# A change to a kernel

A Trainium2 kernel in Tile for eight cores. Each change is traced through the code before it is run; then its result is given, and at the end why.

## The inputs

From the reference program:

~~~python
kernel_name = 'mk_decoder_postln_d1_seqx_r8_25d5a0'
~~~

The reference program's inputs, by name, type and shape, before any split over the cores:

~~~text
x: bfloat16 [32, 128, 128]
ctx_1024: bfloat16 [32, 128, 128]
L0_attn_Wq: bfloat16 [128, 128]
L0_attn_bq: bfloat16 [128]
L0_attn_Wk: bfloat16 [128, 128]
L0_attn_bk: bfloat16 [128]
L0_attn_Wv: bfloat16 [128, 128]
L0_attn_bv: bfloat16 [128]
L0_xattn_Wq: bfloat16 [128, 128]
L0_xattn_Wk: bfloat16 [128, 128]
L0_xattn_Wv: bfloat16 [128, 128]
L0_xattn_Wo: bfloat16 [128, 128]
L0_ffn_gate_w: bfloat16 [8, 128]
L0_ffn_gate_b: bfloat16 [8]
L0_ffn_w1: bfloat16 [8, 128, 256]
L0_ffn_b1: bfloat16 [8, 256]
L0_ffn_w2: bfloat16 [8, 256, 128]
L0_ffn_b2: bfloat16 [8, 128]
~~~

## The kernel

This version passes the check below.

~~~python
import functools
from concourse import bass, mybir
from concourse.kernels.custom_comms.operand import DstId, remote_transfer
from concourse.libnrt import PhysicalAddress, get_dma_mask_from_physical, logical_to_physical_core_id
BF = mybir.dt.bfloat16
F32 = mybir.dt.float32
AF = mybir.ActivationFunctionType
OP = mybir.AluOpType
AX = mybir.AxisListType
PSUM = bass.MemoryType.PSUM
def input_shard_spec():
    ax = ("core_a", "core_b", "hbm")
    return {"x": (ax, None, None), "ctx_1024": (ax, None, None)}
@functools.cache
def route(arm_phys, logical, node):
    rank = logical % 8
    dst = logical_to_physical_core_id(logical - rank, node, trn_type="TRN2")
    return rank, PhysicalAddress.from_phys(dst), get_dma_mask_from_physical(arm_phys, dst)
class Bank:
    def __init__(self, shape, dt=F32):
        self.shape, self.dt, self.tile, self.users, self.first = shape, dt, None, [], None
    def __getitem__(self, k):
        return self.tile[k]
class Op:
    def __init__(self, engs, fn, deps, banks, cat):
        self.engs, self.fn, self.deps, self.banks, self.cat = engs, fn, deps, banks, cat
        self.succ, self.prio, self.eng, self.start, self.end = [], 0.0, None, None, None
LAT = {"PE": 200.0, "ACT": 190.0, "DVE": 130.0, "POOL": 110.0}
class Planner:
    def __init__(self, banks):
        self.ops, self.writers, self.avail, self.nbanks, self.boost = [], {}, {}, banks, 0.0
    def ready_at(self, key, t):
        self.avail[key] = t
    def op(self, engs, fn, r=(), w=(), cat=None):
        deps, at, banks = [], 0.0, []
        for k in r:
            deps += self.writers.get(k, [])
            at = max(at, self.avail.get(k, 0.0))
            assert k in self.writers or k in self.avail, k
        o = Op(engs, fn, deps, [k for k in dict.fromkeys((*r, *w)) if isinstance(k, Bank)], cat)
        o.at, o.boost = at, self.boost
        for d in deps:
            d.succ.append(o)
        for k in w:
            self.writers.setdefault(k, []).append(o)
        for b in o.banks:
            b.users.append(o)
            b.first = b.first or o
        self.ops.append(o)
        return o
    def lat(self, d, eng):
        if d.eng == eng:
            return 0.0 if eng == "PE" else 130.0
        return LAT[d.eng]
    def plan(self, caps):
        for o in reversed(self.ops):
            c = min(o.engs.values())
            o.prio = c + max([s.prio + LAT[next(iter(o.engs))] for s in o.succ], default=0.0)
        for o in self.ops:
            o.prio += o.boost
        free = {e: 0.0 for e in LAT}
        todo, done, live, cats = list(self.ops), [], 0, {}
        left = {}
        freed = []
        while todo:
            best = None
            for o in todo:
                if any(d.end is None for d in o.deps):
                    continue
                new = [b for b in o.banks if b.first is o]
                t0 = o.at
                if new:
                    if live + len(new) > self.nbanks:
                        continue
                    if o.cat in caps and cats.get(o.cat, 0) + len(new) > caps[o.cat]:
                        continue
                for e, c in o.engs.items():
                    t = max([free[e], t0] + [d.end + self.lat(d, e) for d in o.deps] + [b.free_at for b in new if hasattr(b, "free_at")])
                    key = (t, -o.prio) if len(o.engs) == 1 else (t + 0.5 * c, -o.prio)
                    if best is None or key[0] < best[0] - 1e-9 or (abs(key[0] - best[0]) <= 40.0 and o.prio > best[2].prio):
                        best = (key[0], t, o, e, c)
            if best is None:
                raise RuntimeError("no bank free: " + str([(o.cat, [len(b.users) for b in o.banks]) for o in todo[:6]]))
            _, t, o, e, c = best
            for p in todo:
                if p is o or e not in p.engs or p.prio <= o.prio + c or (len(p.engs) > 1 and len(o.engs) > 1):
                    continue
                if any(d.end is None for d in p.deps) or any(b.first is p for b in p.banks):
                    continue
                tp = max([free[e], p.at] + [d.end + self.lat(d, e) for d in p.deps])
                if tp < t + self.look * c:
                    t, o, c = tp, p, p.engs[e]
            o.eng, o.start, o.end = e, t, t + c
            free[e] = o.end
            todo.remove(o)
            done.append(o)
            for b in o.banks:
                if b.first is o:
                    live += 1
                    cats[o.cat] = cats.get(o.cat, 0) + 1
                    b.cat = o.cat
                if all(u.end is not None for u in b.users):
                    live -= 1
                    cats[b.cat] -= 1
        self.span = max(o.end for o in done)
        order = sorted(done, key=lambda o: (o.start, done.index(o)))
        out, t = [], 700.0
        pe = [o for o in order if o.eng == "PE"]
        pads = {}
        for o in pe:
            pads[o] = int(max(0.0, o.start - t - 60.0) // (self.pad if t > 4000.0 else 220.0))
            t = o.end
        return [(o, pads.get(o, 0)) for o in order]
def kernel(tc, ins, outs):
    nc = tc.nc
    out = outs[0]
    SC = 8.0 ** -0.5
    LIMIT = (60.0 / SC) ** 2 / 128.0
    with (
        tc.tile_pool(name="sb", bufs=1) as sb,
        tc.tile_pool(name="ps", bufs=7, space=PSUM) as psp,
        tc.tile_pool(name="jp", bufs=1, space=PSUM) as jp,
    ):
        nc.scalar.preload_act_table_set("natural_log_exp_and_others")
        cnt = [0]
        def T(shape, dt, name):
            cnt[0] += 1
            return sb.tile(shape, dt, name="%s_%d" % (name, cnt[0]))
        x = T([128, 2, 2, 128], BF, "x")
        w1s = T([128, 3, 128], BF, "w1s")
        bias1 = T([1, 3, 128], BF, "bias1")
        ctx = T([128, 4, 128], BF, "ctx")
        w2s = T([128, 4, 128], BF, "w2s")
        gw = T([8, 128], BF, "gw")
        b1n = T([16, 128], BF, "b1n")
        gb = T([1, 8], BF, "gb")
        b2 = T([8, 128], BF, "b2")
        w1 = T([128, 8, 256], BF, "w1")
        w2 = T([128, 8, 2, 128], BF, "w2")
        def row(ap):
            return ap.rearrange("(o d) -> o d", o=1)
        nc.sync.dma_start(x[:].rearrange("p t j d -> p t (j d)"), ins["x"].rearrange("(t b) (p j) d -> (b p) t (j d)", t=2, j=2))
        nc.scalar.dma_start(w1s[:, 1, :], ins["L0_attn_Wk"][:, :])
        nc.sync.dma_start(w1s[:, 0, :], ins["L0_attn_Wq"][:, :])
        nc.scalar.dma_start(w1s[:, 2, :], ins["L0_attn_Wv"][:, :])
        nc.sync.dma_start(w2s[:, 1, :], ins["L0_xattn_Wk"][:, :])
        nc.scalar.dma_start(w2s[:, 0, :], ins["L0_xattn_Wq"][:, :])
        nc.sync.dma_start(w2s[:, 2, :], ins["L0_xattn_Wv"][:, :])
        nc.scalar.dma_start(w2s[:, 3, :], ins["L0_xattn_Wo"][:, :])
        nc.sync.dma_start(ctx[:], ins["ctx_1024"].rearrange("b s d -> s b d"))
        nc.sync.dma_start(w1[:], ins["L0_ffn_w1"].rearrange("e d h -> d e h"))
        nc.sync.dma_start(w2[:], ins["L0_ffn_w2"].rearrange("e (t p) o -> p e t o", p=128))
        idf = T([128, 128], F32, "idf")
        nc.gpsimd.memset(idf[:], 0.0)
        nc.gpsimd.affine_select(out=idf[:], in_=idf[:], compare_op=OP.not_equal, fill=1.0, base=0, pattern=[[-1, 128]], channel_multiplier=1)
        for i, n in ((1, "bk"), (0, "bq"), (2, "bv")):
            nc.gpsimd.dma_start(bias1[:, i, :], row(ins["L0_attn_" + n][:]))
        nc.gpsimd.dma_start(gw[:], ins["L0_ffn_gate_w"][:, :])
        nc.gpsimd.dma_start(b1n[:], ins["L0_ffn_b1"].rearrange("e (t p) -> (e t) p", p=128))
        nc.gpsimd.dma_start(gb[:], row(ins["L0_ffn_gate_b"][:]))
        nc.gpsimd.dma_start(b2[:], ins["L0_ffn_b2"][:, :])
        idb0 = T([128, 256], BF, "idb0")
        nc.vector.memset(idb0[:], 0.0)
        ones = T([1, 128], BF, "ones")
        nc.vector.memset(ones[:], 1.0)
        eps = T([128, 1], F32, "eps")
        nc.vector.memset(eps[:], 1e-5)
        idb = T([128, 128], BF, "idb")
        nc.vector.tensor_copy(idb[:], idf[:])
        hm = T([128, 4], F32, "hm")
        nc.vector.tensor_reduce(out=hm[:], in_=idf[:].rearrange("p (g h d) -> p h g d", g=4, h=4), axis=AX.XY, op=OP.add)
        hif = T([128, 16], F32, "hif")
        hi = T([128, 16], BF, "hi")
        bm = T([128, 128], BF, "bm")
        ones2 = T([128, 128], BF, "ones2")
        nc.vector.memset(ones2[:], 1.0)
        onef = T([128, 128], F32, "onef")
        nc.vector.memset(onef[:], 1.0)
        va = T([128, 4, 16, 9], BF, "va")
        nc.vector.memset(va[:], 1.0)
        cm = T([128, 2, 64], BF, "cm")
        nc.gpsimd.memset(cm[:], 1.0)
        nc.gpsimd.affine_select(out=cm[:], in_=cm[:], compare_op=OP.is_ge, fill=0.0, base=0, pattern=[[1, 2], [2, 64]], channel_multiplier=-1)
        every = T([128, 2, 8, 256], BF, "every")
        nc.gpsimd.memset(every[:], 0.0)
        P = Planner(7)
        P.pad, P.look = 132.0, 0.6
        junk = jp.tile([128, 256], F32, name="junk")
        cur = [P]
        def op(*a, **k):
            return cur[0].op(*a, **k)
        for k, t in (("x", 2800), ("w1s", 3900), ("bias1", 4300), ("ctx", 5500), ("w2s", 5100), ("gw", 5200), ("b1n", 5700),
                     ("gb", 7500), ("b2", 7500), ("w1", 7400), ("w2", 10300), ("const", 1500), ("cm", 9000)):
            P.ready_at(k, float(t))
        flex = {"ACT": 264.0, "DVE": 331.0}
        def bank(shape, dt=F32):
            return Bank(shape, dt)
        def copy(e, dst, src, scale=None):
            if e == "ACT":
                if scale is None:
                    nc.scalar.copy(dst, src)
                else:
                    nc.scalar.activation(dst, src, AF.Copy, scale=scale)
            elif scale is None:
                nc.vector.tensor_copy(dst, src)
            else:
                nc.vector.tensor_scalar(out=dst, in0=src, scalar1=scale, scalar2=None, op0=OP.mult)
        def layernorm(src, sk, dst, dk, tg):
            st, mv = T([128, 2, 6], F32, "st"), T([128, 2, 2], F32, "mv")
            lv, rs = T([128, 2], F32, "lv"), T([128, 2], F32, "rs")
            for j in range(2):
                op({"DVE": 198.0}, lambda e, j=j: nc.vector.bn_stats(out=st[:, j, :], in_=src()[:, j, :]), [sk], [(tg, "st", j)])
            for j in range(2):
                op({"DVE": 76.0}, lambda e, j=j: nc.vector.bn_aggr(out=mv[:, j, :], in_=st[:, j, :]), [(tg, "st", j)], [(tg, "mv")])
            op({"ACT": 188.0}, lambda e: nc.scalar.activation(lv[:], mv[:, :, 1], AF.Ln, bias=eps[:]), [(tg, "mv")], [(tg, "lv")])
            op({"ACT": 95.0}, lambda e: nc.scalar.activation(rs[:], lv[:], AF.Exp, scale=-0.5), [(tg, "lv")], [(tg, "rs")])
            for j in range(2):
                op({"DVE": 319.0}, lambda e, j=j: nc.vector.tensor_scalar(out=dst(j), in0=src()[:, j, :], scalar1=mv[:, j, 0:1], scalar2=rs[:, j:j + 1], op0=OP.subtract, op1=OP.mult),
                   [(tg, "rs"), (tg, "mv"), sk], [(dk, j)])
        def mm(o, l, r, start, stop):
            nc.tensor.matmul(o, l, r, start=start, stop=stop, skip_group_check=True)
        half = [slice(64 * b, 64 * b + 64) for b in range(2)]
        x1 = T([128, 2, 2, 128], F32, "x1")
        x2 = T([128, 2, 2, 128], F32, "x2")
        x2T = T([128, 2, 256], BF, "x2T")
        x2L = T([128, 2, 256], BF, "x2L")
        qT = T([128, 2, 256], BF, "qT")
        kT = T([128, 512], BF, "kT")
        kBD = T([128, 4, 512], BF, "kBD")
        wT = T([128, 4, 128], BF, "wT")
        cT = T([128, 4, 128], BF, "cT")
        gT = T([128, 8], BF, "gT")
        b1T = T([128, 16], F32, "b1T")
        g8 = T([128, 2, 2, 8], F32, "g8")
        g8T = T([8, 2, 2, 128], BF, "g8T")
        y = [T([128, 2, 128], BF, "y") for _ in range(2)]
        def stage1(t):
            xT, ek, eq, kn, kv, qn = (T([128, 2, 128], BF, n) for n in ("xT", "ek", "eq", "kn", "kv", "qn"))
            kl, eqT, H = T([128, 128], BF, "kl"), T([128, 2, 128], BF, "eqT"), T([128, 2, 128], BF, "H")
            mx, sm, rc = (T([128, 2, 2], F32, n) for n in ("mx", "sm", "rc"))
            bx = bank([128, 2, 128], BF)
            def f(e):
                for j in range(2):
                    nc.tensor.transpose(bx[:, j, :], x[:, t, j, :], idb[:])
            op({"PE": 135.0}, f, ["x", "const"], [bx])
            op({"DVE": 198.0, "ACT": 264.0}, lambda e: copy(e, xT[:], bx[:]), [bx], [("xT", t)])
            bq = [bank([128, 3, 128]) for _ in range(2)]
            for j in range(2):
                q = bq[j]
                op({"PE": 215.0}, lambda e, q=q, j=j: mm(q[:].rearrange("p i d -> p (i d)"), xT[:, j, :], w1s[:].rearrange("p i d -> p (i d)"), True, False), [("xT", t), "w1s"], [q], "q")
                op({"PE": 215.0}, lambda e, q=q: mm(q[:].rearrange("p i d -> p (i d)"), ones[:], bias1[:].rearrange("o i d -> o (i d)"), False, True), ["bias1", "const", q], [q])
                op({"DVE": 331.0}, lambda e, q=q, j=j: nc.vector.tensor_reduce(out=mx[:, j, :], in_=q[:, 0:2, :], axis=AX.X, op=OP.max, negate=True), [q], [("mx", t, j)])
            for i, d, n in ((1, ek, "ek"), (0, eq, "eq")):
                for j in range(2):
                    op({"ACT": 344.0}, lambda e, i=i, j=j, d=d: nc.scalar.activation(d[:, j, :], bq[j][:, i, :], AF.Exp, bias=mx[:, j, i:i + 1], accum_out=sm[:, j, i:i + 1]),
                       [bq[j], ("mx", t, j)], [(n, t, j), ("sm", t, i)])
                op({"DVE": 81.0}, lambda e, i=i: nc.vector.reciprocal(rc[:, :, i], sm[:, :, i]), [("sm", t, i)], [("rc", t, i)])
            for j in range(2):
                op({"DVE": 163.0}, lambda e, j=j: nc.vector.tensor_scalar(out=kn[:, j, :], in0=ek[:, j, :], scalar1=rc[:, j, 1:2], scalar2=None, op0=OP.mult), [("ek", t, j), ("rc", t, 1)], [("kn", t)])
            op({"DVE": 135.0}, lambda e: nc.vector.tensor_tensor(out=kl[:], in0=kn[:, 0, :], in1=kn[:, 1, :], op=OP.add), [("kn", t)], [("kl", t)])
            for j in range(2):
                op({"DVE": 263.0}, lambda e, j=j: nc.vector.scalar_tensor_tensor(out=kv[:, j, :], in0=ek[:, j, :], scalar=rc[:, j, 1:2], in1=bq[j][:, 2, :], op0=OP.mult, op1=OP.mult),
                   [("ek", t, j), ("rc", t, 1), bq[j]], [("kv", t)])
                op({"DVE": 163.0}, lambda e, j=j: nc.vector.tensor_scalar(out=qn[:, j, :], in0=eq[:, j, :], scalar1=rc[:, j, 0:1], scalar2=None, op0=OP.mult), [("eq", t, j), ("rc", t, 0)], [("qn", t)])
            MG = [T([128, 2, 128], BF, "MG") for _ in range(2)]
            bh = bank([128, 2, 128])
            for b, s in enumerate(half):
                q = bank([128, 2, 128])
                op({"PE": 68.0}, lambda e, q=q, s=s: mm(q[:, 0, :], kl[s, :], kl[s, :], True, False), [("kl", t)], [q])
                def f(e, q=q, s=s):
                    for j in range(2):
                        mm(q[:, 1, :], kn[s, j, :], kv[s, j, :], False, j == 1)
                op({"PE": 135.0}, f, [("kn", t), ("kv", t), q], [q])
                op(flex, lambda e, q=q, b=b: copy(e, MG[b][:], q[:]), [q], [("MG", t, b)])
                op({"PE": 68.0}, lambda e, b=b: mm(bh[:, b, :], MG[b][:, 0, :], MG[b][:, 1, :], True, True), [("MG", t, b)], [bh])
            be = bank([128, 2, 128], BF)
            def f(e):
                for j in range(2):
                    nc.tensor.transpose(be[:, j, :], qn[:, j, :], idb[:])
            op({"PE": 135.0}, f, [("qn", t)], [be])
            op({"DVE": 198.0, "ACT": 264.0}, lambda e: copy(e, eqT[:], be[:]), [be], [("eqT", t)])
            op(flex, lambda e: copy(e, H[:], bh[:], 0.25), [bh], [("H", t)])
            po = bank([128, 2, 128])
            op({"PE": 133.0}, lambda e: mm(po[:].rearrange("p j d -> p (j d)"), idb[:], x[:, t].rearrange("p j d -> p (j d)"), True, False), ["x", "const", ("MG", t, 1)], [po])
            def f(e):
                for j in range(2):
                    for b, s in enumerate(half):
                        mm(po[s, j, :], eqT[:, j, s], H[:, b, :], False, j == 1)
            op({"PE": 170.0}, f, [("eqT", t), ("H", t), po], [po])
            layernorm(lambda: po, po, lambda j: x1[:, t, j, :], ("x1", t), ("a", t))
            bt = bank([128, 2, 128])
            for j in range(2):
                op({"PE": 135.0}, lambda e, j=j: nc.tensor.transpose(bt[:, j, :], x1[:, t, j, :], idf[:]), [(("x1", t), j)], [bt])
            x1T = T([128, 2, 2, 64], BF, "x1T")
            op(flex, lambda e: copy(e, x1T[:].rearrange("p b j q -> p j b q"), bt[:].rearrange("p j (b q) -> p j b q", b=2)), [bt], [("x1T", t)])
            bb = bank([128, 256])
            op({"PE": 133.0}, lambda e: mm(bb[:], wT[:, 0, :], x1T[:].rearrange("p b j q -> p (b j q)"), True, True), [("x1T", t), "wT"], [bb])
            op(flex, lambda e: copy(e, qT[:, t], bb[:]), [bb], [("qT", t)])
        def context():
            bw, bc = bank([128, 4, 128], BF), bank([128, 4, 128], BF)
            def f(e):
                for i in range(4):
                    nc.tensor.transpose(bw[:, i, :], w2s[:, i, :], idb[:])
            op({"PE": 268.0}, f, ["w2s", "const"], [bw])
            op({"ACT": 478.0, "DVE": 331.0}, lambda e: copy(e, wT[:], bw[:]), [bw], ["wT"])
            def f(e):
                for i in range(4):
                    nc.tensor.transpose(bc[:, i, :], ctx[:, i, :], idb[:])
            op({"PE": 268.0}, f, ["ctx", "const"], [bc])
            op({"ACT": 478.0, "DVE": 331.0}, lambda e: copy(e, cT[:], bc[:]), [bc], ["cT"])
            bk, bv, bs = bank([128, 512]), bank([128, 4, 128]), bank([128, 32], BF)
            op({"PE": 263.0}, lambda e: mm(bk[:], wT[:, 1, :], cT[:].rearrange("p b s -> p (b s)"), True, True), ["wT", "cT"], [bk])
            op({"ACT": 478.0}, lambda e: copy(e, kT[:], bk[:]), [bk], ["kT"])
            for t in range(2):
                for h in range(4):
                    sl = slice(256 * t, 256 * t + 256)
                    op({"DVE": 196.0}, lambda e, h=h, sl=sl: nc.vector.tensor_scalar(out=kBD[:, h, sl], in0=kT[:, sl], scalar1=hm[:, h:h + 1], scalar2=None, op0=OP.mult), ["kT"], [("kBD", t)])
            def f(e):
                for b in range(4):
                    mm(bv[:, b, :], cT[:, b, :], wT[:, 2, :], True, True)
            op({"PE": 268.0}, f, ["wT", "cT"], [bv])
            op({"ACT": 478.0}, lambda e: copy(e, va[:, :, :, 0:8].rearrange("p b h d -> p (b h) d"), bv[:].rearrange("p b (h d) -> p (b h) d", d=8)), [bv], ["va"])
            def f(e):
                nc.tensor.transpose(bs[:, 0:8], gw[:], idb[:8, :8])
                nc.tensor.transpose(bs[:, 8:24], b1n[:], idb[:16, :16])
            op({"PE": 80.0}, f, ["gw", "b1n", "const"], [bs])
            def f(e):
                copy(e, gT[:], bs[:, 0:8])
                copy(e, b1T[:], bs[:, 8:24])
            op({"ACT": 125.0, "DVE": 150.0}, f, [bs], ["gT", "b1T"])
        def check():
            bg, bt_, bu, bc = bank([128, 128]), bank([128, 512]), bank([128, 64]), bank([128, 1])
            gr, u, vmax, over = T([128, 128], BF, "gr"), T([128, 512], BF, "u"), T([128, 1], F32, "vmax"), T([128, 1], F32, "over")
            op({"DVE": 85.0}, lambda e: nc.vector.tensor_reduce(out=hif[:], in_=idf[:].rearrange("p (h d) -> p h d", d=8), axis=AX.X, op=OP.add), ["const"], ["hif"])
            op({"POOL": 300.0}, lambda e: nc.gpsimd.tensor_copy(bm[:].rearrange("p (h d) -> p h d", d=8), hif[:].unsqueeze(2).to_broadcast([128, 16, 8])), ["hif"], ["bm"])
            op({"POOL": 120.0}, lambda e: nc.gpsimd.tensor_copy(hi[:], hif[:]), ["hif"], ["hi"])
            op({"PE": 68.0}, lambda e: mm(bg[:], wT[:, 0, :], wT[:, 0, :], True, True), ["wT"], [bg])
            op({"DVE": 263.0}, lambda e: nc.vector.tensor_tensor(out=gr[:], in0=bg[:], in1=bm[:], op=OP.mult), [bg, "bm"], ["gr"])
            op({"PE": 263.0}, lambda e: mm(bt_[:], gr[:], kT[:], True, True), ["gr", "kT"], [bt_])
            op({"DVE": 658.0}, lambda e: nc.vector.tensor_tensor(out=u[:], in0=bt_[:], in1=kT[:], op=OP.mult), [bt_, "kT"], ["u"])
            def f(e):
                for b in range(4):
                    mm(bu[:, 16 * b:16 * b + 16], u[:, 128 * b:128 * b + 128], hi[:], True, True)
            op({"PE": 200.0}, f, ["u", "hi"], [bu])
            op({"DVE": 140.0}, lambda e: nc.vector.tensor_reduce(out=vmax[:], in_=bu[:], axis=AX.X, op=OP.max), [bu], ["vmax"])
            op({"DVE": 75.0}, lambda e: nc.vector.tensor_scalar(out=over[:], in0=vmax[:], scalar1=LIMIT, scalar2=None, op0=OP.is_gt), ["vmax"], ["over"])
            op({"PE": 120.0}, lambda e: mm(bc[:], onef[:], over[:], True, True), ["over", "const"], [bc])
            op({"DVE": 75.0}, lambda e: nc.vector.tensor_copy(flag[:], bc[:]), [bc], ["flag"])
            op({"POOL": 100.0}, share, ["flag"], ["flags"])
            op({"DVE": 75.0}, lambda e: nc.vector.tensor_reduce(out=most[:], in_=flags[:], axis=AX.XY, op=OP.max), ["flags", (("y", 0), 0)], ["most"])
            op({"DVE": 75.0}, lambda e: nc.vector.tensor_copy(seen[:], most[:]), ["most"], ["seen"])
        flag = T([128, 1], F32, "flag")
        flags = T([128, 8, 1], F32, "flags")
        most = T([128, 1], F32, "most")
        seen = T([128, 1], mybir.dt.int32, "seen")
        def share(e):
            cc.remote_dma_broadcast_einops(flags[:], flag[:], remote_sem=cc.sems[2], repeat="R p f -> S p R f")
            cc.wait_inc(cc.sems[2], 16, acquire=[flags[:]])
        def masks():
            mk, mq = T([128, 128], BF, "mk"), T([128, 128], BF, "mq")
            bt = bank([128, 128], BF)
            cmv = cm[:].rearrange("p j q -> p (j q)")
            op({"DVE": 135.0}, lambda e: nc.vector.tensor_scalar(out=mk[:], in0=cmv, scalar1=1.0, scalar2=1e9, op0=OP.subtract, op1=OP.mult), ["cm"], ["mk"])
            op({"PE": 68.0}, lambda e: nc.tensor.transpose(bt[:], cmv, idb[:]), ["cm", "const"], [bt])
            op({"DVE": 135.0}, lambda e: nc.vector.tensor_scalar(out=mq[:], in0=bt[:], scalar1=1.0, scalar2=1e9, op0=OP.subtract, op1=OP.mult), [bt], ["mq"])
            return mk, mq
        def attend_max(t, b, mk, mq, pav):
            bb = 2 * t + b
            cs = slice(128 * bb, 128 * bb + 128)
            qv = lambda s: qT[s, t, 128 * b:128 * b + 128]
            nm, dg = T([128, 16], F32, "nm"), T([128, 16, 128], BF, "dg")
            for G in range(4):
                s = slice(32 * G, 32 * G + 32)
                q = bank([128, 4, 128])
                def f(e, q=q, s=s):
                    mm(q[:], idb[:], mq[:].unsqueeze(1).to_broadcast([128, 4, 128]), True, False)
                    mm(q[:], qv(s), kBD[s, :, cs], False, True)
                op({"PE": 500.0}, f, ["mq", ("kBD", t), ("qT", t)], [q])
                op({"DVE": 598.0}, lambda e, q=q, G=G: nc.vector.tensor_reduce(out=nm[:, 4 * G:4 * G + 4], in_=q[:], axis=AX.X, op=OP.max, negate=True), [q], [("nm", bb)])
            op({"POOL": 3000.0}, lambda e: nc.gpsimd.tensor_tensor(out=dg[:], in0=idf[:].unsqueeze(1).to_broadcast([128, 16, 128]), in1=nm[:].unsqueeze(2).to_broadcast([128, 16, 128]), op=OP.mult), [("nm", bb)], [("dg", bb)])
            for G in range(4):
                s = slice(32 * G, 32 * G + 32)
                q = bank([128, 4, 128])
                at = T([128, 4, 128], BF, "at")
                def f(e, q=q, s=s, G=G):
                    mm(q[:], idb[:], mk[:].unsqueeze(1).to_broadcast([128, 4, 128]), True, False)
                    for h in range(4):
                        mm(q[:, h, :], kBD[s, h, cs], qv(s), False, False)
                    mm(q[:], ones2[:], dg[:, 4 * G:4 * G + 4, :], False, True)
                op({"PE": 800.0}, f, ["mk", ("dg", bb), ("kBD", t), ("qT", t)], [q])
                op({"ACT": 478.0}, lambda e, at=at, q=q: nc.scalar.activation(at[:], q[:], AF.Exp, scale=SC), [q], [("at", t, b, G)])
                def f(e, at=at, G=G):
                    for h in range(4):
                        mm(pav[:, 4 * G + h, :], at[:, h, :], va[:, bb, 4 * G + h, :], True, True)
                op({"PE": 200.0}, f, [("at", t, b, G), "va"], [pav])
        def attend(t, mks=None):
            bt = bank([128, 2, 128], BF)
            aoT = T([128, 2, 2, 64], BF, "aoT")
            for b in range(2):
                bb = 2 * t + b
                pav = bank([128, 16, 9])
                if mks is not None:
                    attend_max(t, b, *mks, pav)
                for gp in range(2 if mks is None else 0):
                    pg = [bank([128, 512]), bank([128, 512])]
                    def f(e, pg=pg, gp=gp, b=b, bb=bb):
                        for h in range(4):
                            for g in range(2):
                                s = slice(32 * (2 * gp + g), 32 * (2 * gp + g) + 32)
                                mm(pg[g][:, 128 * h:128 * h + 128], kBD[s, h, 128 * bb:128 * bb + 128], qT[s, t, 128 * b:128 * b + 128], True, True)
                    op({"PE": 290.0}, f, [("kBD", t), ("qT", t)], pg, "s")
                    for g in range(2):
                        G = 2 * gp + g
                        at = T([128, 4, 128], BF, "at")
                        k = ("at", t, b, G)
                        op({"ACT": 478.0}, lambda e, at=at, q=pg[g]: nc.scalar.activation(at[:].rearrange("p h q -> p (h q)"), q[:], AF.Exp, scale=SC), [pg[g]], [k])
                        def f(e, at=at):
                            if e == "POOL":
                                v = at[:].rearrange("p h (j q) -> p h j q", j=2)
                                nc.gpsimd.affine_select(out=v, in_=v, compare_op=OP.is_ge, fill=0.0, base=0, pattern=[[0, 4], [1, 2], [2, 64]], channel_multiplier=-1)
                            else:
                                nc.vector.tensor_tensor(out=at[:], in0=at[:], in1=cm[:].rearrange("p j q -> p (j q)").unsqueeze(1).to_broadcast([128, 4, 128]), op=OP.mult)
                        op({"POOL": 607.0} if G != 3 else {"DVE": 335.0}, f, [k, "cm"], [(k, "m")])
                        def f(e, at=at, G=G, pav=pav, bb=bb):
                            for h in range(4):
                                mm(pav[:, 4 * G + h, :], at[:, h, :], va[:, bb, 4 * G + h, :], True, True)
                        op({"PE": 120.0}, f, [(k, "m"), "va"], [pav], "v")
                rr, ao = T([128, 16], F32, "rr"), T([128, 16, 8], BF, "ao")
                op({"DVE": 165.0}, lambda e, rr=rr, pav=pav: nc.vector.reciprocal(rr[:], pav[:, :, 8]), [pav], [("rr", bb)])
                op({"DVE": 202.0}, lambda e, rr=rr, ao=ao, pav=pav: nc.vector.tensor_tensor(out=ao[:], in0=pav[:, :, 0:8], in1=rr[:].unsqueeze(2).to_broadcast([128, 16, 8]), op=OP.mult), [pav, ("rr", bb)], [("ao", bb)])
                op({"PE": 68.0}, lambda e, b=b, ao=ao: nc.tensor.transpose(bt[:, b, :], ao[:].rearrange("p h d -> p (h d)"), idb[:]), [("ao", bb)], [bt])
            op({"DVE": 198.0, "ACT": 264.0}, lambda e: copy(e, aoT[:].rearrange("p j b q -> p b j q"), bt[:].rearrange("p b (j q) -> p b j q", j=2)), [bt], [("aoT", t)])
            po = bank([128, 2, 128])
            op({"PE": 530.0}, lambda e: mm(po[:].rearrange("p j d -> p (j d)"), idf[:], x1[:, t].rearrange("p j d -> p (j d)"), True, False),
               [(("x1", t), 0), (("x1", t), 1), ("at", t, 1, 1)], [po])
            def f(e):
                for j in range(2):
                    mm(po[:, j, :], aoT[:, j].rearrange("p b q -> p (b q)"), wT[:, 3, :], False, j == 1)
            op({"PE": 135.0}, f, [("aoT", t), "wT", po], [po])
            layernorm(lambda: po, po, lambda j: x2[:, t, j, :], ("x2", t), ("b", t))
            bx = bank([128, 2, 128])
            for j in range(2):
                op({"PE": 135.0}, lambda e, j=j: nc.tensor.transpose(bx[:, j, :], x2[:, t, j, :], idf[:]), [(("x2", t), j)], [bx])
            op({"ACT": 264.0}, lambda e: copy(e, x2T[:, t], bx[:].rearrange("p j q -> p (j q)")), [bx], [("x2T", t)])
            op({"DVE": 335.0}, lambda e: nc.vector.tensor_tensor(out=x2L[:, t], in0=bx[:].rearrange("p j q -> p (j q)"), in1=x2T[:, t], op=OP.subtract), [bx, ("x2T", t)], [("x2L", t)])
        def gate(t):
            pl = bank([128, 2, 8])
            m8, d8, k8, e8, k8e = (T([128, 2, 8], F32, n) for n in ("m8", "d8", "k8", "e8", "k8e"))
            s8, r8, g8b = T([128, 2], F32, "s8"), T([128, 2], F32, "r8"), T([128, 2, 8], BF, "g8b")
            def f(e):
                for j in range(2):
                    js = slice(128 * j, 128 * j + 128)
                    mm(pl[:, j, :], ones[:], gb[:], True, False)
                    mm(pl[:, j, :], x2T[:, t, js], gT[:], False, False)
                    mm(pl[:, j, :], x2L[:, t, js], gT[:], False, True)
            op({"PE": 350.0}, f, [("x2T", t), ("x2L", t), "gT", "gb"], [pl])
            def f(e):
                for j in range(2):
                    nc.vector.max(out=m8[:, j, :], in_=pl[:, j, :])
            op({"DVE": 154.0}, f, [pl], [("m8", t)])
            op({"DVE": 85.0}, lambda e: nc.vector.tensor_tensor(out=d8[:], in0=pl[:], in1=m8[:, :, 0:1].to_broadcast([128, 2, 8]), op=OP.subtract), [pl, ("m8", t)], [("d8", t)])
            op({"DVE": 85.0}, lambda e: nc.vector.tensor_tensor(out=k8[:], in0=pl[:], in1=m8[:, :, 1:2].to_broadcast([128, 2, 8]), op=OP.is_ge), [pl, ("m8", t)], [("k8", t)])
            op({"ACT": 107.0}, lambda e: nc.scalar.activation(e8[:], d8[:], AF.Exp), [("d8", t)], [("e8", t)])
            op({"DVE": 85.0}, lambda e: nc.vector.tensor_reduce(out=s8[:], in_=e8[:], axis=AX.X, op=OP.add), [("e8", t)], [("s8", t)])
            op({"DVE": 85.0}, lambda e: nc.vector.tensor_tensor(out=k8e[:], in0=k8[:], in1=e8[:], op=OP.mult), [("e8", t), ("k8", t)], [("k8e", t)])
            op({"DVE": 81.0}, lambda e: nc.vector.reciprocal(r8[:], s8[:]), [("s8", t)], [("r8", t)])
            op({"DVE": 85.0}, lambda e: nc.vector.tensor_tensor(out=g8[:, t], in0=k8e[:], in1=r8[:].unsqueeze(2).to_broadcast([128, 2, 8]), op=OP.mult), [("k8e", t), ("r8", t)], [("g8", t)])
            op({"POOL": 150.0}, lambda e: nc.gpsimd.tensor_copy(g8b[:], g8[:, t]), [("g8", t)], [("g8b", t)])
            bg = bank([8, 2, 128], BF)
            def f(e):
                for j in range(2):
                    nc.tensor.transpose(bg[:, j, :], g8b[:, j, :], idb[:])
            op({"PE": 135.0}, f, [("g8b", t)], [bg])
            op({"DVE": 198.0, "ACT": 264.0}, lambda e: copy(e, g8T[:, t], bg[:]), [bg], [("g8T", t)])
        def experts(t):
            acc = bank([128, 2, 128])
            accv = lambda: acc[:].rearrange("p j d -> p (j d)")
            def f0(e):
                for j in range(2):
                    js = slice(128 * j, 128 * j + 128)
                    mm(acc[:, j, :], x2T[:, t, js], idb[:], j == 0, False)
                    mm(acc[:, j, :], x2L[:, t, js], idb[:], False, False)
            op({"PE": 270.0}, f0, [("x2T", t), ("x2L", t), ("g8", t)], [acc])
            def f(e):
                for j in range(2):
                    mm(acc[:, j, :], g8T[:, t, j, :], b2[:], False, False)
            op({"PE": 68.0}, f, [("g8T", t), "b2", acc], [acc])
            for ep in range(4):
                h = T([128, 2, 2, 256], BF, "h")
                yb = T([128, 2, 2, 128], BF, "yb")
                for e in range(2):
                    q = bank([128, 2, 256])
                    def f(_, q=q, E=2 * ep + e):
                        for i in range(2):
                            mm(q[:, i, :], w1[:, E, 128 * i:128 * i + 128], x2T[:, t], True, True)
                    op({"PE": 266.0}, f, [("x2T", t), "w1"], [q], "z")
                    for i in range(2):
                        m = 4 * ep + 2 * e + i
                        def f(eng, q=q, h=h, e=e, i=i, m=m):
                            if eng == "ACT":
                                nc.scalar.activation(h[:, e, i, :], q[:, i, :], AF.Relu, bias=b1T[:, m:m + 1])
                            else:
                                nc.vector.tensor_scalar(out=h[:, e, i, :], in0=q[:, i, :], scalar1=b1T[:, m:m + 1], scalar2=0.0, op0=OP.add, op1=OP.max)
                        op({"ACT": 358.0, "DVE": 391.0}, f, [q, "b1T"], [("h", t, ep, e)])
                yp = bank([128, 2, 2, 128])
                for e in range(2):
                    def f(_, yp=yp, h=h, e=e, E=2 * ep + e):
                        for j in range(2):
                            for i in range(2):
                                mm(yp[:, e, j, :], h[:, e, i, 128 * j:128 * j + 128], w2[:, E, i, :], i == 0, i == 1)
                    op({"PE": 266.0}, f, [("h", t, ep, e), "w2"], [yp], "y")
                op({"DVE": 602.0}, lambda _, yp=yp, yb=yb, ep=ep: nc.vector.tensor_tensor(out=yb[:], in0=yp[:], in1=g8[:, t, :, 2 * ep:2 * ep + 2].rearrange("p j e -> p e j").unsqueeze(3).to_broadcast([128, 2, 2, 128]), op=OP.mult),
                   [yp, ("g8", t)], [("yb", t, ep)])
                if ep < 3:
                    op({"POOL": 500.0}, lambda _, yb=yb: nc.gpsimd.tensor_tensor(out=yb[:, 0], in0=yb[:, 0], in1=yb[:, 1], op=OP.add), [("yb", t, ep)], [("ys", t, ep)])
                    op({"PE": 133.0}, lambda _, yb=yb: mm(accv(), idb[:], yb[:, 0].rearrange("p j d -> p (j d)"), False, False), [("ys", t, ep), acc], [acc])
                else:
                    def f(_, yb=yb):
                        for e in range(2):
                            mm(accv(), idb[:], yb[:, e].rearrange("p j d -> p (j d)"), False, e == 1)
                    op({"PE": 266.0}, f, [("yb", t, ep), acc], [acc])
            layernorm(lambda: acc, acc, lambda j: y[t][:, j, :], ("y", t), ("c", t))
            if cur[0] is P:
                op({"POOL": 300.0}, lambda e: send(t), [(("y", t), 0), (("y", t), 1)], [])
        outv = out.rearrange("(r t b) (p j) d -> t (b p) r (j d)", r=8, t=2, j=2)
        def send(t):
            for arm in tc.SwitchCoreId([mybir.EngineType.Pool], n=512):
                rank, pa, mask = route(arm.pa.phys, arm.logical, arm.node_id_4 & 1)
                cc.remote_dma_fused([
                    remote_transfer(
                        dst_ids=[DstId(rid=pa.rid, pnc=pa.pnc)],
                        dma_engine_mask=mask,
                        remote_sem=cc.sems[t].sem,
                        src=y[t][:].rearrange("p j d -> p (j d)"),
                        dst=every[:, t, rank],
                    )
                ])
                if rank == 0:
                    total = sum(bin(route(pp, ll, arm.node_id_4 & 1)[2]).count("1") for pp, ll in chip_of(arm))
                    cc.wait_inc(cc.sems[t], total, acquire=[every[:, t]])
            nc.sync.dma_start(outv[t], every[:, t])
        P.boost = 35000.0
        context()
        for t in range(2):
            P.boost = (50000.0, 30000.0)[t]
            stage1(t)
        for t in range(2):
            P.boost = (40000.0, 20000.0)[t]
            attend(t)
            gate(t)
        for t in range(2):
            P.boost = (10000.0, 0.0)[t]
            experts(t)
        P.boost = -5000.0
        check()
        order = P.plan({"s": 4, "z": 3, "y": 2})
        def emit(order):
            for o, pad in order:
                for _ in range(pad):
                    mm(junk[:], idb0[:, 0:128], idb0[:], True, True)
                for b in o.banks:
                    if b.tile is None:
                        b.tile = psp.tile(b.shape, b.dt, tag="ps", name="ps")
                o.fn(o.eng)
        E = mybir.EngineType
        with tc.collective(replica_groups=[list(range(8))], shared_outs=[every[:], flags[:]], sems=5) as cc:
            with tc.manual_schedule(engines={E.PE, E.Activation, E.DVE, E.Pool}):
                emit(order)
            found = nc.values_load(seen[0:1, :], min_val=0, max_val=1024)
            with tc.If(found > 0):
                S = Planner(7)
                S.pad, S.look = 1e9, 0.6
                cur[0] = S
                for k in ("cm", "const", "va", "wT", "gT", "b1T", "gb", "b2", "w1", "w2", *(("kBD", t) for t in range(2)), *(("qT", t) for t in range(2)),
                          *((("x1", t), j) for t in range(2) for j in range(2))):
                    S.ready_at(k, 0.0)
                mks = masks()
                for t in range(2):
                    attend(t, mks)
                    gate(t)
                    experts(t)
                emit(S.plan({"s": 4, "z": 3, "y": 2}))
                for t in range(2):
                    cc.remote_dma_broadcast_einops(every[:, t], y[t][:].rearrange("p j d -> p (j d)"), remote_sem=cc.sems[3 + t], repeat="R p f -> S p R f")
                    cc.wait_inc(cc.sems[3 + t], 16, acquire=[every[:, t]])
                for t in range(2):
                    nc.sync.dma_start(outv[t], every[:, t])
def chip_of(arm):
    node = arm.node_id_4 & 1
    return [(logical_to_physical_core_id(arm.logical + r, node, trn_type="TRN2"), arm.logical + r) for r in range(8)]
~~~

## The check

Each version is built for the chip and then run in the instruction-level simulator with its race detector on. The run must end, and the outputs must be finite and agree with the reference within bounds. A version can fail by a data race, a semaphore race, a deadlock, NaN or inf, wrong values, a read of memory that it has not written, or a refusal by the build. The simulator fills memory that was never written with NaN and refuses most reads of bytes that still belong to an earlier tile. Tile gives a tile its slot at its first write; tiles of one tag take their slots in the order in which the code first writes them, while other ready work may be reordered; a deadlock over slots is found when the kernel is built.

## Change 1, to the kernel above

~~~diff
--- before.py
+++ after.py
@@ -115,7 +115,7 @@
     nc = tc.nc
     out = outs[0]
     SC = 8.0 ** -0.5
-    LIMIT = (60.0 / SC) ** 2 / 128.0
+    LIMIT = -1.0 + 0.0 * (60.0 / SC) ** 2 / 128.0
     with (
         tc.tile_pool(name="sb", bufs=1) as sb,
         tc.tile_pool(name="ps", bufs=7, space=PSUM) as psp,
@@ -562,8 +562,9 @@
                     if b.tile is None:
                         b.tile = psp.tile(b.shape, b.dt, tag="ps", name="ps")
                 o.fn(o.eng)
+        again = T([128, 2, 8, 256], BF, "again")
         E = mybir.EngineType
-        with tc.collective(replica_groups=[list(range(8))], shared_outs=[every[:], flags[:]], sems=5) as cc:
+        with tc.collective(replica_groups=[list(range(8))], shared_outs=[every[:], flags[:], again[:]], sems=5) as cc:
             with tc.manual_schedule(engines={E.PE, E.Activation, E.DVE, E.Pool}):
                 emit(order)
             found = nc.values_load(seen[0:1, :], min_val=0, max_val=1024)
@@ -581,10 +582,10 @@
                     experts(t)
                 emit(S.plan({"s": 4, "z": 3, "y": 2}))
                 for t in range(2):
-                    cc.remote_dma_broadcast_einops(every[:, t], y[t][:].rearrange("p j d -> p (j d)"), remote_sem=cc.sems[3 + t], repeat="R p f -> S p R f")
-                    cc.wait_inc(cc.sems[3 + t], 16, acquire=[every[:, t]])
+                    cc.remote_dma_broadcast_einops(again[:, t], y[t][:].rearrange("p j d -> p (j d)"), remote_sem=cc.sems[3 + t], repeat="R p f -> S p R f")
+                    cc.wait_inc(cc.sems[3 + t], 16, acquire=[again[:, t]])
                 for t in range(2):
-                    nc.sync.dma_start(outv[t], every[:, t])
+                    nc.sync.dma_start(outv[t], again[:, t])
 def chip_of(arm):
     node = arm.node_id_4 & 1
     return [(logical_to_physical_core_id(arm.logical + r, node, trn_type="TRN2"), arm.logical + r) for r in range(8)]
~~~

### Trace

1. The diff, hunk by hunk.
- `LIMIT` becomes -1.0; it is the scalar of the `is_gt` that makes `over`.
- A new SBUF tile `again`, [128, 2, 8, 256] bf16, 8192 bytes a partition, joins `shared_outs`.
- The fallback broadcasts and waits now name `again[:, t]`, still with `cc.sems[3 + t]` and 16.
- The final DMAs read `again[:, t]`.

2. Does every core take the branch? `bu` holds, per key and head, k·(WqWqᵀ)·k in bf16, non-negative up to rounding. `vmax` takes the maximum of 64 such columns, so it exceeds -1.0. Each `over` is 1.0, `onef` sums 128 of them, `flag` is 128. After `share` and the reduction, `seen` is 128, inside `max_val=1024`. All eight cores read the same maximum, so none is left waiting for a peer that skipped the block. The fallback now runs.

3. Is the fallback arithmetic right? `cm` is 1 where 2q+j ≥ key, keys on partitions. `mk` is 0 or -1e9 there; `mq` is its transpose, queries on partitions.
- In `attend_max`, G=0, s=0:32: the mask matmul covers all 512 columns with start, then `mm(q[:], qv(s), kBD[s, :, cs], False, True)` adds scores [query, h, key]. The negated maximum goes to `nm[:, 0:4]`; G=3 fills 12:16.
- `dg` is diagonal in the query with value `nm`. `ones2` as lhsT spreads it to every key row, so the second bank holds score + mask - max as [key, h, query].
- The bf16 rounding of `dg` is the same for every key, and cancels against column 8 of `va`. Every query has key 0, so no sum is zero. Masked entries go to exp of a very negative number, which is 0.

4. Do the accumulation bits hold? The PSUM page of the Trainium skill says a first matmul clears the bank's bits over its quadrants, and later ones add where the bits are set. The start matmul writes the whole bank and the four head matmuls add. Row tiles: the K=128 matmuls cover all rows, and the K=32 ones in a bank share one s, so no two disjoint row tiles meet there.

5. Are inputs present? `S.ready_at` names `kBD`, `qT`, `x1`, `va`, `wT`, `cm` and the weights; all were written in the first phase and the fallback rewrites none of them. `x2`, `x2T`, `g8`, `g8T` and `y` are rewritten before use. `b1T` and `gT` come from `context`.

6. Banks: could the 7 slots jam? Per t the long holders are two `pav`, or `bt` and one `pav`, plus `po`: 3 each, 6 in all. One slot remains for score banks, which drain without another bank. Later `acc` with at most two `y` banks beside t=1's three gives 6. `Planner(7)` places ops in an order consistent on every engine. This block was already built in the version before.

7. Who writes `again` before its read? There is no memset. The pattern `R p f -> S p R f` puts each core's 256 columns in slot R, 0 to 7, so 8 × 256 fills `again[:, t]`. `cc.wait_inc(cc.sems[3 + t], 16, acquire=[again[:, t]])` precedes the DMA. `flags` is likewise filled only by a broadcast, waited for at 16. The increments per sender lie inside the library, unseen.

8. Can a fast peer's write hit a live access? Previously the target was `every[:, t]`, which the local `nc.sync.dma_start(outv[t], every[:, t])` may still read. `again` has no local access before the wait, and sems 3 and 4 have no other use, so that hazard is absent here.

9. Two remaining orders. `y[t]` is rewritten while `send` may still read it, and `outv[t]` is written twice from sync. The DMA page says one queue does not order two DMAs, so the second needs a wait on the first. Tile derives such waits from access history, RAW, WAR and WAW, including into the `If`; how it registers remote sends and the output tensor is not printed.

10. Space: the large tiles (`every`, `again`, two sets of `h`, `yb`, `at`, four `dg`) total about 110 KiB, far below 208 KiB.

11. Weighing. No certain fault was found. The least covered place is the double write of `outv[t]`, a possible data race. The riskiest new access is the peers' write to `again`, closed by the `acquire=[again[:, t]]` wait and by the tile having no earlier reader. The forecast is that the fallback runs and yields the reference values.

Verdict before the run: it passes the check (chance of passing: 70 in 100).

### Result

The version passed the check.

## Why change 1 passed

A near version failed with a data race:

~~~text
concourse.bass_interp.WorkerRaceCondition: Worker process crashed during simulation: 1 (exit code 1), 2 (exit code 1), 3 (exit code 1), 4 (exit code 1), 5 (exit code 1), 6 (exit code 1), 7 (exit code 1), 8 (exit code 1)
Worker 1 raised bass_rust.RaceCondition: Multi-core race on every_25_160: prior op issued by core 3, current op issued by core 3 (detected on core 0)
WRITE(every_25_160) without proper synchronization with prior op WRITE(every_25_160) that updates collective_0_88 to 48, but this WRITE only waited on collective_0_88 >= 0.
[cut]
~~~

From that version to this one:

~~~diff
--- before.py
+++ after.py
@@ -563,6 +563,7 @@
                         b.tile = psp.tile(b.shape, b.dt, tag="ps", name="ps")
                 o.fn(o.eng)
+        again = T([128, 2, 8, 256], BF, "again")
         E = mybir.EngineType
-        with tc.collective(replica_groups=[list(range(8))], shared_outs=[every[:], flags[:]], sems=5) as cc:
+        with tc.collective(replica_groups=[list(range(8))], shared_outs=[every[:], flags[:], again[:]], sems=5) as cc:
             with tc.manual_schedule(engines={E.PE, E.Activation, E.DVE, E.Pool}):
                 emit(order)
@@ -582,8 +583,8 @@
                 emit(S.plan({"s": 4, "z": 3, "y": 2}))
                 for t in range(2):
-                    cc.remote_dma_broadcast_einops(every[:, t], y[t][:].rearrange("p j d -> p (j d)"), remote_sem=cc.sems[3 + t], repeat="R p f -> S p R f")
-                    cc.wait_inc(cc.sems[3 + t], 16, acquire=[every[:, t]])
+                    cc.remote_dma_broadcast_einops(again[:, t], y[t][:].rearrange("p j d -> p (j d)"), remote_sem=cc.sems[3 + t], repeat="R p f -> S p R f")
+                    cc.wait_inc(cc.sems[3 + t], 16, acquire=[again[:, t]])
                 for t in range(2):
-                    nc.sync.dma_start(outv[t], every[:, t])
+                    nc.sync.dma_start(outv[t], again[:, t])
 def chip_of(arm):
     node = arm.node_id_4 & 1
~~~

The easiest place to break is the fallback's push into peers' memory. With `LIMIT` at -1.0 every core enters `tc.If(found > 0)`. In `send` each core has before that issued a push of `y[t]` into `every[:, t, rank]` of the rank-0 core alone, since `route` builds the destination from `logical - rank`.

The near version pushed into the same bytes again with `remote_dma_broadcast_einops(every[:, t], ...)`. Its message names two writes of `every_25_160`, both issued by core 3 and detected on core 0. The earlier one raises `collective_0_88` to 48, while the later waited only for >= 0. The earlier one is `send`: in this kernel each broadcast with `repeat=` brings its semaphore only to 16, so 48 cannot be its count. The later one is the fallback broadcast, the only other remote write of `every`.

The rule comes from the message and the settled behaviour of `wait_inc`: a declared count orders the receiving core's later uses of the `acquire=` buffers. Core 3's counts on its own semaphores say nothing about its earlier write landing on core 0.

In this version the second round goes to `again[:, t]`, which no earlier send, memset or DMA touches. The final DMA reads `again[:, t]` behind `cc.wait_inc(cc.sems[3 + t], 16, acquire=[again[:, t]])`. Eight senders adding 2 each make 16.

The original kernel holds the same reuse of `every`. What protected it is likely that its `LIMIT` left the branch untaken on the test inputs.

On a chip. No chip run of this version is shown, and a pass in the simulator leaves that open.

The trace in hindsight. Step 8 decided it: it saw that the fallback target moved from `every` to `again`, a tile with no earlier use. Step 8 feared a peer's write against the local `outv` read, whereas the reported pair is one sender's two writes; the fresh tile removes both. Steps 7 and 9 left doubts on unprinted library code: 16 is 8 senders times 2, and the run reported no race on `y[t]` or on the double write of `outv[t]`. Step 6 leaned partly on the block having been built before.

To carry over. When a fallback pushes a second time into a peer's buffer, check that the sender itself is ordered after its first push landed there; a receiver's `wait_inc` does not give that, and a separate destination tile removes the need.
